# A change to a kernel

A Trainium2 kernel in Tile for eight cores. Each change is traced through the code before it is run; then its result is given, and at the end why.

## The inputs

From the reference program:

~~~python
kernel_name = 'mk_flamingo_gated_d1_seqx_r4_95759a'
_drawn_inputs = setup_float32
def setup_float32(seed: int=0):
    np.random.seed(seed)
    _w = jnp.asarray
    def _rec_inputs():
        import jax
        import jax.numpy as jnp
        _rk = jax.random.key(0)
        x = 7.22e-05 + 1 * jax.random.normal(jax.random.fold_in(_rk, 1), (16, 128, 512), jnp.float32)
        _lenS = 128 - jax.random.randint(jax.random.fold_in(_rk, 7), (16,), 0, max(1, 128 // 4) + 1, jnp.int32)
        _lenS2 = 128 - jax.random.randint(jax.random.fold_in(_rk, 8), (16,), 0, max(1, 128 // 4) + 1, jnp.int32)
        _ctx_2048P = jax.random.normal(jax.random.fold_in(_rk, 11), (16, 16, 512), jnp.float32)
        _ctx_2048c = jax.random.dirichlet(jax.random.fold_in(_rk, 511), 0.3 * jnp.ones((16,), jnp.float32), (16, 128))
        _ctx_2048t = jnp.einsum('bsk,bkd->bsd', _ctx_2048c, _ctx_2048P)
        _ctx_2048t = _ctx_2048t * jax.lax.rsqrt(jnp.mean(jnp.square(_ctx_2048t)) + 1e-12) * 0.953939
        ctx_2048 = 4.13588e-05 + 0.999923 * (_ctx_2048t + 0.3 * jax.random.normal(jax.random.fold_in(_rk, 611), (16, 128, 512), jnp.float32))
        _g = jax.random.normal(jax.random.fold_in(_rk, 9001), (2, 1), jnp.float32)
        _g = jnp.sign(_g) * jnp.maximum(jnp.abs(_g), 1.0) + (_g == 0) * 1.0
        g_xattn = _g[0]
        g_ffn = _g[1]
        return (x, ctx_2048, g_xattn, g_ffn)
    x, ctx_2048, g_xattn, g_ffn = _rec_inputs()
    def _L0_xattn_setup():
        import jax, jax.numpy as jnp
        import numpy as np
        N_HEAD = 8
        key = jax.random.key(0)
        k1, k2, k3 = jax.random.split(key, 3)
        b, d, m = (4, 256, 512)
        c, n = (256, 512)
        q = jax.random.normal(k1, (b, d, m), dtype=jnp.float32)
        k = jax.random.normal(k2, (d // d * b, d, n), dtype=jnp.float32).reshape(b, d, n)
        v = jax.random.normal(k3, (b, c, n), dtype=jnp.float32)
        return {'q': q, 'k': k, 'v': v}
    _L0_xattn_all = _L0_xattn_setup()
    _L0_xattn_in = {k: v for k, v in _L0_xattn_all.items() if k in ()}
    del _L0_xattn_all
    def _L0_ffn_setup():
        import jax, jax.numpy as jnp
        import numpy as np
        B, S, H, E = (4, 512, 512, 8)
        key = jax.random.key(0)
        k_x, k_wg, k_w, k_b = jax.random.split(key, 4)
        x = jax.random.normal(k_x, (B, S, H), dtype=jnp.float32)
        wg = jax.random.normal(k_wg, (H, E), dtype=jnp.float32) * (1.0 / np.sqrt(H))
        W = jax.random.normal(k_w, (E, H, H), dtype=jnp.float32) * (1.0 / np.sqrt(H))
        b = jax.random.normal(k_b, (E, H), dtype=jnp.float32) * 0.01
        return {'x': x, 'wg': wg, 'W': W, 'b': b}
    _L0_ffn_all = _L0_ffn_setup()
    _L0_ffn_in = {k: v for k, v in _L0_ffn_all.items() if k in ('wg', 'W', 'b')}
    del _L0_ffn_all
    return {'x': x, 'ctx_2048': ctx_2048, 'g_xattn': g_xattn, 'g_ffn': g_ffn, 'L0_ffn_wg': _L0_ffn_in['wg'], 'L0_ffn_W': _L0_ffn_in['W'], 'L0_ffn_b': _L0_ffn_in['b']}
def setup_float32(seed=0):
    import zlib
    import numpy as np
    out = dict(_drawn_inputs(seed))
    spreads = {}
    factors = {'L0_ffn_b': 8.0}
    for name, (base, spread) in spreads.items():
        noise = np.random.default_rng([zlib.crc32(name.encode()), seed]).standard_normal(out[name].shape)
        drawn = base * np.exp(spread * noise) if base else spread * noise
        out[name] = jnp.asarray(drawn.astype(out[name].dtype))
    for name, factor in factors.items():
        out[name] = (out[name] * factor).astype(out[name].dtype)
    return out
def setup_inputs():
    return {k: jnp.asarray(v).astype(jnp.bfloat16) for k, v in setup_float32(0).items()}
~~~

## The kernel

This version passes the check below.

~~~python
import concourse.bass as bass
from concourse import mybir
from concourse.masks import make_identity
ALU = mybir.AluOpType
ACTF = mybir.ActivationFunctionType
AX = mybir.AxisListType
BF = mybir.dt.bfloat16
F32 = mybir.dt.float32
U32 = mybir.dt.uint32
GROUPS = [list(range(8))]
SHARD = ("core_a", "core_b", "hbm")
def input_shard_spec():
    return {
        "x": (SHARD, None, None),
        "ctx_2048": (SHARD, None, None),
        "L0_ffn_W": (SHARD, None, None),
    }
def kernel(tc, ins, outs):
    nc = tc.nc
    x, ctx = ins["x"], ins["ctx_2048"]
    W, wg, bias = ins["L0_ffn_W"], ins["L0_ffn_wg"], ins["L0_ffn_b"]
    gx, gf = ins["g_xattn"], ins["g_ffn"]
    out = outs[0]
    V, G, S, T = nc.vector, nc.gpsimd, nc.scalar, nc.tensor
    with (
        tc.sbuf_pool(name="const", bufs=1) as cp,
        tc.sbuf_pool(name="work", bufs=2) as wp,
        tc.sbuf_pool(name="probs", bufs=3) as pp,
        tc.psum_pool(name="ps_s3", bufs=1) as ps3,
        tc.psum_pool(name="ps_s2", bufs=1) as ps2,
        tc.psum_pool(name="ps_a", bufs=1) as psa,
        tc.psum_pool(name="ps_o", bufs=1) as pso,
        tc.psum_pool(name="ps_x", bufs=1) as psx,
    ):
        x0 = [cp.tile([128, 512], BF, name=f"x0{b}") for b in range(2)]
        kk = [cp.tile([128, 512], BF, name=f"kk{b}") for b in range(2)]
        wsb = cp.tile([128, 4, 512], BF, name="wsb")
        wgs = cp.tile([128, 4, 8], BF, name="wgs")
        bsb = cp.tile([40, 512], BF, name="bsb")
        th_in = cp.tile([128, 2], BF, name="th_in")
        th = cp.tile([128, 2], F32, name="th")
        nc.sync.dma_start(out=x0[0][:], in_=x[0])
        S.dma_start(out=kk[0][:], in_=ctx[0])
        nc.sync.dma_start(out=wsb[:], in_=W[0].rearrange("(c p) h -> p c h", p=128))
        S.dma_start(out=x0[1][:], in_=x[1])
        S.dma_start(out=kk[1][:], in_=ctx[1])
        nc.sync.dma_start(out=wgs[:], in_=wg.rearrange("(c p) e -> p c e", p=128))
        nc.sync.dma_start(out=bsb[32:40, :], in_=bias[:, :])
        nc.sync.dma_start(out=th_in[:, 0:1], in_=gx[None, :].to_broadcast([128, 1]))
        xT = [cp.tile([128, 4, 128], BF, name=f"xT{b}") for b in range(2)]
        vT = [cp.tile([128, 4, 8, 17], BF, name=f"vT{b}") for b in range(2)]
        qh = [[cp.tile([128, 512], BF, name=f"qh{b}{p}") for p in range(2)] for b in range(2)]
        dummy = cp.tile([128, 1], F32, name="dummy")
        pidx = cp.tile([128, 1], mybir.dt.int32, name="pidx")
        par_i = cp.tile([128, 1], mybir.dt.int32, name="par_i")
        mpar = cp.tile([128, 2], F32, name="mpar")
        nhalf = cp.tile([128, 1], F32, name="nhalf")
        ident = cp.tile([128, 128], BF, name="ident")
        avg = cp.tile([128, 128], BF, name="avg")
        sel = cp.tile([8, 8, 128], BF, name="sel")
        iota8 = cp.tile([128, 8], F32, name="iota8")
        def consts():
            V.memset(dummy[:], 0.0)
            S.activation(dummy[:], dummy[:], ACTF.Exp)
            G.iota(pidx[:], pattern=[[0, 1]], base=0, channel_multiplier=1)
            G.memset(nhalf[:], -0.5)
            make_identity(nc, ident[:])
            for b in range(2):
                V.memset(vT[b][:, :, :, 16:17], 1.0)
            V.memset(avg[:], 1.0 / 512)
            V.tensor_scalar(par_i[:], pidx[:], 4, 1, ALU.logical_shift_right, ALU.bitwise_and)
            V.tensor_copy(mpar[:, 1:2], par_i[:])
            V.tensor_scalar(mpar[:, 0:1], mpar[:, 1:2], -1.0, 1.0, ALU.mult, ALU.add)
        def consts2():
            G.dma_start(out=th_in[:, 1:2], in_=gf[None, :].to_broadcast([128, 1]))
            G.iota(
                iota8[:], pattern=[[1, 8]], base=0, channel_multiplier=0, allow_small_or_imprecise_dtypes=True
            )
            G.memset(sel[:], 0.0)
            G.affine_select(
                out=sel[:], in_=sel[:], pattern=[[-1, 8], [0, 128]], compare_op=ALU.not_equal,
                fill=1.0, base=0, channel_multiplier=1,
            )
        def rstd_of(dst, var_ap, n):
            ve = wp.tile([128, 1], F32, name="ve")
            V.tensor_scalar(ve[:n], var_ap, 1e-5, None, ALU.add)
            G.tensor_tensor(dst, ve[:n], nhalf[:n], ALU.pow)
        stat = {}
        def prep(b):
            st = wp.tile([128, 6], F32, name="bnst")
            V.bn_stats(st[:], x0[b][:])
            ag = cp.tile([128, 2], F32, name=f"bnag{b}")
            V.bn_aggr(ag[:], st[:])
            rs = wp.tile([128, 1], F32, name="rs")
            rstd_of(rs[:], ag[:, 1:2], 128)
            rm = cp.tile([128, 2], F32, name=f"rm{b}")
            V.tensor_scalar(rm[:], mpar[:], rs[:], None, ALU.mult)
            stat[b] = (ag, rm)
        def prep_q(b, p):
            ag, rm = stat[b]
            V.tensor_scalar(qh[b][p][:], x0[b][:], ag[:, 0:1], rm[:, p : p + 1], ALU.subtract, ALU.mult)
        def tr_v(b):
            tv = psx.tile([128, 4, 128], BF, name="xx")
            for c in range(4):
                T.transpose(tv[:, c], kk[b][:, c * 128 : (c + 1) * 128], ident[:])
            V.tensor_copy(vT[b][:, :, :, 0:16], tv[:].rearrange("p c (h r) -> p c h r", h=8))
        def tr_x(b):
            tx = psx.tile([128, 4, 128], BF, name="xx")
            for c in range(4):
                T.transpose(tx[:, c], x0[b][:, c * 128 : (c + 1) * 128], ident[:])
            V.tensor_copy(xT[b][:], tx[:])
        wT = cp.tile([128, 4, 512], BF, name="wT")
        wall = cp.tile([128, 8, 2048], BF, name="wall")
        def w_tr(c):
            tw = psx.tile([128, 512], BF, name="xx")
            for o in range(4):
                T.transpose(tw[:, o * 128 : (o + 1) * 128], wsb[:, o, c * 128 : (c + 1) * 128], ident[:])
            V.tensor_copy(wT[:, c], tw[:])
        def w_gather():
            with tc.collective(replica_groups=GROUPS, shared_outs=[wall[:]], sems=1) as cc:
                inc = cc.remote_dma_broadcast_einops(
                    wall[:], wT[:].rearrange("p c o -> p (c o)"), remote_sem=cc.sems[0], repeat="R p f -> S p R f"
                )
                cc.wait_inc(cc.sems[0], inc, acquire=[wall[:]])
        items = [(2 * b + p, c, j) for b in range(2) for p in range(2) for c in range(4) for j in range(4)]
        units, i = [], 0
        while i < 64:
            n = 3 if len(units) % 2 == 0 else 2
            units.append(items[i : i + n])
            i += n
        acc = {}
        def qk_exp(u):
            its = units[u]
            n = 3 if u % 2 == 0 else 2
            sp = (ps3 if u % 2 == 0 else ps2).tile([128, n, 512], F32, name=f"s{n}")
            for k, (g, c, j) in enumerate(its):
                b, p = g // 2, g % 2
                T.matmul(
                    sp[:, k], lhsT=kk[b][32 * j : 32 * j + 32, c * 128 : (c + 1) * 128],
                    rhs=qh[b][p][32 * j : 32 * j + 32, :], start=True, stop=True,
                )
            pr = pp.tile([128, n, 512], BF, name=f"p{n}")
            S.activation(pr[:, : len(its)], sp[:, : len(its)], ACTF.Exp, scale=0.25)
            return pr
        def pv(pr, k, g, c, j):
            b, p = g // 2, g % 2
            if c == 0 and j == 0:
                acc[g] = psa.tile([128, 4, 4, 17], F32, name="acc")
            for mc in range(4):
                T.matmul(
                    acc[g][:, mc, j], lhsT=pr[:, k, mc * 128 : (mc + 1) * 128], rhs=vT[b][:, c, 2 * j + p],
                    start=(c == 0 and j == 0 and mc == 0), stop=(c == 3 and j == 3 and mc == 3),
                    skip_group_check=True,
                )
        def act_tiles(nm, dt):
            return [cp.tile([128, 4, 128], dt, name=f"{nm}{b}") for b in range(2)]
        x1T, x1b = act_tiles("x1T", F32), act_tiles("x1b", BF)
        xh, xl, sq = act_tiles("xh", BF), act_tiles("xl", BF), act_tiles("sq", BF)
        def part(t, p):
            return t[:].rearrange("p a (j q r) -> p q a j r", j=4, q=2)[:, p]
        def post_attn(g):
            b, p = g // 2, g % 2
            a = acc[g]
            rec = wp.tile([128, 4, 4], F32, name="rec")
            V.reciprocal(rec[:], a[:, :, :, 16])
            at = wp.tile([128, 4, 4, 16], F32, name="at")
            V.scalar_tensor_tensor(
                at[:].rearrange("p a j r -> p (a j) r"), a[:, :, :, 0:16].rearrange("p a j r -> p (a j) r"),
                th[:, 0:1], rec[:].rearrange("p a j -> p (a j)").unsqueeze(2).to_broadcast([128, 16, 16]),
                ALU.mult, ALU.mult,
            )
            V.tensor_tensor(part(x1T[b], p), at[:], part(xT[b], p), ALU.add)
            V.tensor_copy(part(x1b[b], p), part(x1T[b], p))
        def center(g):
            b, p = g // 2, g % 2
            m = psx.tile([128, 4, 16], F32, name="xx")
            for mc in range(4):
                T.matmul(m[:], lhsT=avg[:], rhs=part(x1b[b], p)[:, mc], start=mc == 0, stop=mc == 3)
            xc = wp.tile([128, 4, 4, 16], F32, name="xc")
            V.tensor_tensor(xc[:], part(x1T[b], p), m[:].unsqueeze(1).to_broadcast([128, 4, 4, 16]), ALU.subtract)
            V.tensor_copy(part(xh[b], p), xc[:])
            V.tensor_tensor(part(xl[b], p), xc[:], part(xh[b], p), ALU.subtract)
            V.tensor_tensor(part(sq[b], p), part(xh[b], p), part(xh[b], p), ALU.mult)
        def ffn(b):
            n = 128
            tail = b == 1
            center(2 * b + 1)
            yield 150, 1700, False
            lg = psx.tile([n, 9], F32, name="xx")
            for mc in range(4):
                T.matmul(lg[:, 0:8], lhsT=xh[b][:, mc], rhs=wgs[:, mc], start=mc == 0, stop=False, skip_group_check=True)
                T.matmul(lg[:, 0:8], lhsT=xl[b][:, mc], rhs=wgs[:, mc], start=False, stop=False, skip_group_check=True)
            for mc in range(4):
                T.matmul(lg[:, 8:9], lhsT=sq[b][:, mc], rhs=avg[:, 0:1], start=False, stop=mc == 3, skip_group_check=True)
            rs = wp.tile([n, 1], F32, name="rs2")
            rstd_of(rs[:], lg[:, 8:9], n)
            ls = wp.tile([n, 8], F32, name="ls")
            V.tensor_copy(ls[:], lg[:, 0:8])
            mx = wp.tile([n, 8], F32, name="mx")
            V.max(mx[:], ls[:])
            mi = wp.tile([n, 8], U32, name="mi")
            V.max_index(mi[:], mx[:], ls[:])
            mif = wp.tile([n, 1], F32, name="mif")
            V.tensor_copy(mif[:], mi[:, 0:1])
            nm = wp.tile([n, 1], F32, name="nm")
            V.tensor_scalar(nm[:], mx[:, 0:1], rs[:], -1.0, ALU.mult, ALU.mult)
            ex = wp.tile([n, 8], F32, name="ex")
            sm = wp.tile([n, 1], F32, name="sm")
            S.activation(ex[:], ls[:], ACTF.Exp, bias=nm[:], scale=rs[:], accum_out=sm[:])
            gt = wp.tile([n, 1], F32, name="gt")
            V.reciprocal(gt[:], sm[:])
            V.tensor_tensor(gt[:], gt[:], th[:n, 1:2], ALU.mult)
            cc = wp.tile([n, 40], BF, name="cc")
            V.memset(cc[:], 0.0)
            V.tensor_scalar(cc[:, 32:40], iota8[:n], mif[:], gt[:], ALU.is_equal, ALU.mult)
            V.tensor_scalar(cc[:, 0:8], cc[:, 32:40], rs[:], None, ALU.mult)
            yield 350, 2500, False
            ct = psx.tile([40, n], BF, name="xx")
            T.transpose(ct[:], cc[:], ident[:n, :n])
            cs = wp.tile([40, n], BF, name="cs")
            V.tensor_copy(cs[:], ct[:])
            yield 80, 400, False
            xm = wp.tile([128, 8, 4, n], BF, name="xm")
            for h in range(2):
                mp = psx.tile([128, 4, n], F32, name="xx")
                for e in range(4):
                    T.matmul(mp[:, e], lhsT=sel[:, h * 4 + e], rhs=cs[0:8], start=True, stop=True)
                ms = wp.tile([128, 4, n], BF, name="ms")
                if tail:
                    S.copy(ms[:], mp[:])
                else:
                    V.tensor_copy(ms[:], mp[:])
                for e in range(4):
                    V.tensor_tensor(
                        xm[:, h * 4 + e], xh[b][:],
                        ms[:, e].unsqueeze(1).to_broadcast([128, 4, n]), ALU.mult
                    )
                yield 500, 800, False
            ov = out.rearrange("(r b) t f -> b t r f", b=2)[b]
            pieces = [(0, 512)] if b == 0 else [(0, 256), (256, 512)]
            ys = []
            for lo, hi in pieces:
                f = hi - lo
                if not tail:
                    o = pso.tile([128, 512], F32, name="o")
                elif lo == 0:
                    o = ps2.tile([128, 2, 512], F32, name="s2")[:, 0, 0:f]
                else:
                    o = ps3.tile([128, 3, 512], F32, name="s3")[:, 0, 0:f]
                for mc in range(lo // 128, hi // 128):
                    T.matmul(
                        o[:, mc * 128 - lo : mc * 128 - lo + 128], lhsT=x1b[b][:, mc], rhs=ident[:],
                        start=mc == lo // 128, stop=False, skip_group_check=True,
                    )
                T.matmul(
                    o[:, 0:f], lhsT=cs[32:40], rhs=bsb[32:40, lo:hi],
                    start=False, stop=False, skip_group_check=True,
                )
                yield 600, 0, True
                for e in range(8):
                    for mc in range(4):
                        T.matmul(
                            o[:, 0:f], lhsT=xm[:, e, mc], rhs=wall[:, e, mc * 512 + lo : mc * 512 + hi],
                            start=False, stop=e == 7 and mc == 3, skip_group_check=True,
                        )
                        yield f * 0.52 + 16, 0, True
                y = cp.tile([128, f], BF, name=f"y{b}{lo}")
                if tail:
                    hf = f // 2
                    S.copy(y[:, 0:hf], o[:, 0:hf])
                    V.tensor_copy(y[:, hf:f], o[:, hf:f])
                else:
                    V.tensor_copy(y[:], o[:, 0:f])
                ys.append((y, lo, hi))
            evs = [cp.tile([128, 8, hi - lo], BF, name=f"ev{b}{lo}") for _, lo, hi in ys]
            with tc.collective(replica_groups=GROUPS, shared_outs=[ev[:] for ev in evs], sems=len(ys)) as cc2:
                incs = [
                    cc2.remote_dma_broadcast_einops(ev[:], y[:], remote_sem=sem, repeat="R p f -> S p R f")
                    for ev, (y, lo, hi), sem in zip(evs, ys, cc2.sems)
                ]
                for ev, (y, lo, hi), sem, inc in zip(evs, ys, cc2.sems, incs):
                    cc2.wait_inc(sem, inc, acquire=[ev[:]])
                    nc.sync.dma_start(out=ov[:, :, lo:hi], in_=ev[:])
            yield 0, 0, True
        class Task:
            def __init__(self, gen, ready):
                self.gen, self.ready, self.bulk = gen, ready, False
        back = []
        now = 0.0
        def run_back(budget):
            used = 0.0
            while True:
                for t in list(back):
                    if t.ready <= now + used and (not t.bulk or used < budget):
                        break
                else:
                    return used
                try:
                    cost, delay, t.bulk = next(t.gen)
                    used += cost
                    t.ready = now + used + delay
                except StopIteration:
                    back.remove(t)
        def once(fn, cost):
            fn()
            yield cost, 0, False
        PE, ACT, DVE, POOL = (
            mybir.EngineType.PE, mybir.EngineType.Activation, mybir.EngineType.DVE, mybir.EngineType.Pool,
        )
        nu = len(units)
        prs, pend = {}, []
        bulk_on = False
        with tc.manual_schedule(engines={PE, ACT, DVE, POOL}):
            consts()
            prep(0)
            prep_q(0, 0)
            tr_v(0)
            consts2()
            prs[0] = qk_exp(0)
            w_tr(0)
            prs[1] = qk_exp(1)
        with tc.manual_schedule(engines={PE, ACT}):
            back += [Task(once(lambda c=c: w_tr(c), 450), c * 1000) for c in range(1, 4)]
            back.append(Task(once(w_gather, 0), 4001))
            prep_q(0, 1)
            prep(1)
            back.append(Task(once(lambda: tr_x(0), 450), 5000))
            for p in range(2):
                prep_q(1, p)
            back.append(Task(once(lambda: tr_v(1), 450), 8000))
            back.append(Task(once(lambda: tr_x(1), 450), 10000))
            for u in range(nu + 3):
                t_exp, t_pe = 0.0, 0.0
                if u < nu:
                    t_exp = len(units[u]) * 427 + 50
                if u + 1 < nu and u + 1 not in prs:
                    prs[u + 1] = qk_exp(u + 1)
                    t_pe += 480 if bulk_on else 645
                if u == 4:
                    S.activation(th[:], th_in[:], ACTF.Tanh)
                if 1 <= u <= nu:
                    pend += [(prs[u - 1], k, it) for k, it in enumerate(units[u - 1])]
                hold = False
                while pend and not hold:
                    pr, k, it = pend.pop(0)
                    pv(pr, k, *it)
                    t_pe += 108
                    if it[1] == 3 and it[2] == 3:
                        post_attn(it[0])
                        hold = True
                        if it[0] % 2 == 0:
                            back.append(Task(once(lambda g=it[0]: center(g), 150), now + 2500))
                        else:
                            back.append(Task(ffn(it[0] // 2), now + 2200))
                bulk_on = any(t.bulk for t in back)
                bg = run_back(max(t_exp - t_pe, 500 if bulk_on else 0))
                now += max(t_exp, t_pe + bg)
            while back:
                if run_back(200) == 0:
                    now += 100
~~~

## The check

Each version is built for the chip and then run in the instruction-level simulator with its race detector on. The run must end, and the outputs must be finite and agree with the reference within bounds. A version can fail by a data race, a semaphore race, a deadlock, NaN or inf, wrong values, a read of memory that it has not written, or a refusal by the build. The simulator fills memory that was never written with NaN and refuses most reads of bytes that still belong to an earlier tile. Tile gives a tile its slot at its first write; tiles of one tag take their slots in the order in which the code first writes them, while other ready work may be reordered; a deadlock over slots is found when the kernel is built. The race detector takes semaphore waits and drains, with what follows from them, as order. Queue order serves between TensorE's matmuls and transposes, except in the row-tile case below; on another engine it does not order a compute instruction's write after an earlier compute instruction's read, whatever the distance. It also counts as data races, when nothing orders them, two engines on one PSUM bank and 32-partition quadrant, reads included; two matmuls from different row tiles of one tiling mode into one bank and quadrant; and two Pool instructions in which different Q7 cores both read or both write the same 16 partitions, the cores being counted from each operand's start partition. A wait on an engine's compute instruction covers its earlier compute instructions. Most reads of SBUF or PSUM bytes last written under another tensor's name are refused, padding included.

## Change 1, to the kernel above

~~~diff
--- before.py
+++ after.py
@@ -1,3 +1,4 @@
+import math
 import concourse.bass as bass
 from concourse import mybir
 from concourse.masks import make_identity
@@ -58,6 +59,7 @@
         ident = cp.tile([128, 128], BF, name="ident")
         avg = cp.tile([128, 128], BF, name="avg")
         sel = cp.tile([8, 8, 128], BF, name="sel")
+        ebase = cp.tile([128, 1], F32, name="ebase")
         iota8 = cp.tile([128, 8], F32, name="iota8")
         def consts():
             V.memset(dummy[:], 0.0)
@@ -68,11 +70,11 @@
             for b in range(2):
                 V.memset(vT[b][:, :, :, 16:17], 1.0)
             V.memset(avg[:], 1.0 / 512)
+            V.memset(ebase[:], math.e)
             V.tensor_scalar(par_i[:], pidx[:], 4, 1, ALU.logical_shift_right, ALU.bitwise_and)
             V.tensor_copy(mpar[:, 1:2], par_i[:])
             V.tensor_scalar(mpar[:, 0:1], mpar[:, 1:2], -1.0, 1.0, ALU.mult, ALU.add)
         def consts2():
-            G.dma_start(out=th_in[:, 1:2], in_=gf[None, :].to_broadcast([128, 1]))
             G.iota(
                 iota8[:], pattern=[[1, 8]], base=0, channel_multiplier=0, allow_small_or_imprecise_dtypes=True
             )
@@ -81,6 +83,7 @@
                 out=sel[:], in_=sel[:], pattern=[[-1, 8], [0, 128]], compare_op=ALU.not_equal,
                 fill=1.0, base=0, channel_multiplier=1,
             )
+            G.dma_start(out=th_in[:, 1:2], in_=gf[None, :].to_broadcast([128, 1]))
         def rstd_of(dst, var_ap, n):
             ve = wp.tile([128, 1], F32, name="ve")
             V.tensor_scalar(ve[:n], var_ap, 1e-5, None, ALU.add)
@@ -202,11 +205,17 @@
             V.max_index(mi[:], mx[:], ls[:])
             mif = wp.tile([n, 1], F32, name="mif")
             V.tensor_copy(mif[:], mi[:, 0:1])
-            nm = wp.tile([n, 1], F32, name="nm")
-            V.tensor_scalar(nm[:], mx[:, 0:1], rs[:], -1.0, ALU.mult, ALU.mult)
             ex = wp.tile([n, 8], F32, name="ex")
             sm = wp.tile([n, 1], F32, name="sm")
-            S.activation(ex[:], ls[:], ACTF.Exp, bias=nm[:], scale=rs[:], accum_out=sm[:])
+            if tail:
+                nm = wp.tile([n, 1], F32, name="nm")
+                V.tensor_scalar(nm[:], mx[:, 0:1], rs[:], -1.0, ALU.mult, ALU.mult)
+                S.activation(ex[:], ls[:], ACTF.Exp, bias=nm[:], scale=rs[:], accum_out=sm[:])
+            else:
+                df = wp.tile([n, 8], F32, name="df")
+                V.tensor_scalar(df[:], ls[:], mx[:, 0:1], rs[:], ALU.subtract, ALU.mult)
+                G.tensor_tensor(ex[:], ebase[:n].to_broadcast([n, 8]), df[:], ALU.pow)
+                V.reduce_sum(sm[:], ex[:], axis=AX.X)
             gt = wp.tile([n, 1], F32, name="gt")
             V.reciprocal(gt[:], sm[:])
             V.tensor_tensor(gt[:], gt[:], th[:n, 1:2], ALU.mult)
@@ -221,7 +230,7 @@
             V.tensor_copy(cs[:], ct[:])
             yield 80, 400, False
             xm = wp.tile([128, 8, 4, n], BF, name="xm")
-            for h in range(2):
+            def masks(h):
                 mp = psx.tile([128, 4, n], F32, name="xx")
                 for e in range(4):
                     T.matmul(mp[:, e], lhsT=sel[:, h * 4 + e], rhs=cs[0:8], start=True, stop=True)
@@ -232,12 +241,12 @@
                     V.tensor_copy(ms[:], mp[:])
                 for e in range(4):
                     V.tensor_tensor(
-                        xm[:, h * 4 + e], xh[b][:],
-                        ms[:, e].unsqueeze(1).to_broadcast([128, 4, n]), ALU.mult
+                        xm[:, h * 4 + e], xh[b][:], ms[:, e].unsqueeze(1).to_broadcast([128, 4, n]), ALU.mult
                     )
-                yield 500, 800, False
+            masks(0)
+            yield 400, 900, False
             ov = out.rearrange("(r b) t f -> b t r f", b=2)[b]
-            pieces = [(0, 512)] if b == 0 else [(0, 256), (256, 512)]
+            pieces = [(0, 512)] if b == 0 else [(0, 384), (384, 512)]
             ys = []
             for lo, hi in pieces:
                 f = hi - lo
@@ -253,10 +262,12 @@
                         start=mc == lo // 128, stop=False, skip_group_check=True,
                     )
                 T.matmul(
-                    o[:, 0:f], lhsT=cs[32:40], rhs=bsb[32:40, lo:hi],
-                    start=False, stop=False, skip_group_check=True,
+                    o[:, 0:f], lhsT=cs[32:40], rhs=bsb[32:40, lo:hi], start=False, stop=False, skip_group_check=True
                 )
-                yield 600, 0, True
+                if lo == 0:
+                    yield 700, 500, False
+                    masks(1)
+                    yield 400, 0, True
                 for e in range(8):
                     for mc in range(4):
                         T.matmul(
@@ -285,76 +296,113 @@
         class Task:
             def __init__(self, gen, ready):
                 self.gen, self.ready, self.bulk = gen, ready, False
-        back = []
-        now = 0.0
-        def run_back(budget):
-            used = 0.0
-            while True:
-                for t in list(back):
-                    if t.ready <= now + used and (not t.bulk or used < budget):
-                        break
-                else:
-                    return used
-                try:
-                    cost, delay, t.bulk = next(t.gen)
-                    used += cost
-                    t.ready = now + used + delay
-                except StopIteration:
-                    back.remove(t)
         def once(fn, cost):
             fn()
             yield cost, 0, False
+        back = []
+        def step_back(t, bulk_ok):
+            for task in list(back):
+                if task.ready > t or (task.bulk and not bulk_ok):
+                    continue
+                try:
+                    cost, delay, task.bulk = next(task.gen)
+                except StopIteration:
+                    back.remove(task)
+                    return 0.0
+                task.ready = t + cost + delay
+                return cost
+            return None
         PE, ACT, DVE, POOL = (
             mybir.EngineType.PE, mybir.EngineType.Activation, mybir.EngineType.DVE, mybir.EngineType.Pool,
         )
         nu = len(units)
-        prs, pend = {}, []
-        bulk_on = False
+        prs, pend, exp_end = {}, [], {}
+        state = {"pe": 0.0, "hold": 0.0}
+        def add(fn, cost, ready):
+            back.append(Task(once(fn, cost), ready))
+        def qk_step(u):
+            warm = any(t.bulk for t in back)
+            prs[u] = qk_exp(u)
+            state["pe"] += 480 if warm else 645
+            exp_end[u] = max(exp_end.get(u - 1, 0.0), state["pe"] + 200) + len(units[u]) * 427 + 50
+        def pv_step():
+            while pend:
+                pr, k, it = pend[0]
+                if it[1] == 0 and it[2] == 0 and state["pe"] < state["hold"]:
+                    break
+                pend.pop(0)
+                pv(pr, k, *it)
+                state["pe"] += 105
+                if it[1] == 3 and it[2] == 3:
+                    g = it[0]
+                    post_attn(g)
+                    state["hold"] = state["pe"] + 800
+                    if g % 2 == 0:
+                        add(lambda: center(g), 150, state["pe"] + (1700 if g == 0 else 6500))
+                    else:
+                        back.append(Task(ffn(g // 2), state["pe"] + 1700))
+        def settle():
+            while back:
+                for task in back:
+                    task.ready = 0.0
+                state["pe"] += step_back(state["pe"], True)
+        def fill(until, least):
+            n = 0
+            while back and (state["pe"] + 100 < until or n < least):
+                c = step_back(state["pe"], True)
+                if c is None:
+                    if least and not any(t.bulk for t in back):
+                        least = 0
+                    if state["pe"] + 100 >= until:
+                        break
+                    state["pe"] += 50
+                else:
+                    n += c > 0
+                    state["pe"] += c
+        def unit_step(u):
+            if u > 0:
+                bulk = any(t.bulk for t in back)
+                fill(exp_end.get(u - 1, exp_end[min(u - 1, nu - 1)]), 1 if bulk else 0)
+                state["pe"] = max(state["pe"], exp_end[u - 1] + 150 if u <= nu else 0)
+            if u + 1 < nu:
+                qk_step(u + 1)
+            if u == 4:
+                S.activation(th[:], th_in[:], ACTF.Tanh)
+            if 1 <= u <= nu:
+                pend.extend((prs[u - 1], k, it) for k, it in enumerate(units[u - 1]))
+            pv_step()
+        def w_chain():
+            for c in range(4):
+                w_tr(c)
+                yield 430, 700, False
+            w_gather()
+            yield 0, 0, False
+        def late_prep():
+            prep(1)
+            for p in range(2):
+                prep_q(1, p)
         with tc.manual_schedule(engines={PE, ACT, DVE, POOL}):
             consts()
             prep(0)
             prep_q(0, 0)
             tr_v(0)
+            qk_step(0)
+            unit_step(0)
             consts2()
-            prs[0] = qk_exp(0)
-            w_tr(0)
-            prs[1] = qk_exp(1)
+            back.append(Task(w_chain(), 0))
+            add(lambda: (prep_q(0, 1), late_prep()), 0, 1500)
+            add(lambda: tr_x(0), 430, 4500)
+            for u in range(1, 6):
+                unit_step(u)
+            settle()
         with tc.manual_schedule(engines={PE, ACT}):
-            back += [Task(once(lambda c=c: w_tr(c), 450), c * 1000) for c in range(1, 4)]
-            back.append(Task(once(w_gather, 0), 4001))
-            prep_q(0, 1)
-            prep(1)
-            back.append(Task(once(lambda: tr_x(0), 450), 5000))
-            for p in range(2):
-                prep_q(1, p)
-            back.append(Task(once(lambda: tr_v(1), 450), 8000))
-            back.append(Task(once(lambda: tr_x(1), 450), 10000))
-            for u in range(nu + 3):
-                t_exp, t_pe = 0.0, 0.0
-                if u < nu:
-                    t_exp = len(units[u]) * 427 + 50
-                if u + 1 < nu and u + 1 not in prs:
-                    prs[u + 1] = qk_exp(u + 1)
-                    t_pe += 480 if bulk_on else 645
-                if u == 4:
-                    S.activation(th[:], th_in[:], ACTF.Tanh)
-                if 1 <= u <= nu:
-                    pend += [(prs[u - 1], k, it) for k, it in enumerate(units[u - 1])]
-                hold = False
-                while pend and not hold:
-                    pr, k, it = pend.pop(0)
-                    pv(pr, k, *it)
-                    t_pe += 108
-                    if it[1] == 3 and it[2] == 3:
-                        post_attn(it[0])
-                        hold = True
-                        if it[0] % 2 == 0:
-                            back.append(Task(once(lambda g=it[0]: center(g), 150), now + 2500))
-                        else:
-                            back.append(Task(ffn(it[0] // 2), now + 2200))
-                bulk_on = any(t.bulk for t in back)
-                bg = run_back(max(t_exp - t_pe, 500 if bulk_on else 0))
-                now += max(t_exp, t_pe + bg)
+            add(lambda: tr_v(1), 430, 8000)
+            add(lambda: tr_x(1), 430, 10000)
+            for u in range(6, nu + 1):
+                unit_step(u)
+            while pend:
+                state["pe"] = max(state["pe"], state["hold"])
+                pv_step()
             while back:
-                if run_back(200) == 0:
-                    now += 100
+                c = step_back(state["pe"], True)
+                state["pe"] += 50 if c is None else c
~~~

### Trace

1. Hunks in order.
- `import math`, `ebase` [128,1] F32 in `cp`, and `V.memset(ebase[:], math.e)` in `consts`.
- `consts2`: the Pool DMA into `th_in[:, 1:2]` moves after the `sel` fill.
- `ffn`: for b=0 the softmax becomes `df`, a Pool `pow` and `V.reduce_sum`. For b=1 it stays as it was.
- `masks(h)` becomes a function. `masks(1)` moves into the piece loop, after the opening matmuls of `o`.
- Tail pieces become (0,384) and (384,512).
- The scheduler is rewritten: `step_back`, `fill`, `settle`, `unit_step`, `w_chain`, `late_prep`. Units 0 to 5 and all weight work now lie in the block that orders all four engines.

2. Space. `ebase` and `df` cost a few dozen bytes per partition. The tail `y` tiles hold 384+128 columns against 256+256, and the `ev` tiles likewise, so their sums stay. PSUM is 3+2+1+1+1 = 8 banks as before. No growth matters.

3. Is the Pool `pow` legal and right? `ebase[:n].to_broadcast([n, 8])`, `df` and `ex` are all SBUF fp32 starting at partition 0, so no PSUM operand reaches Pool, and every core serves its own 16 partitions. `rstd_of` already uses `ve ** nhalf`, so the operand order gives e**df. `df = (ls - mx) * rs` has two F32 pointer scalars, which the Trainium skill requires to share a dtype. The largest entry is e**0 = 1, and `sm` is at least 1. This equals the former Exp with bias `-mx*rs` and scale `rs`; the values hold.

4. Is `th` complete before use? The `gf` DMA is in `consts2`, emitted before unit 1. The Tanh is at `u == 4`. The first reader is `post_attn(0)`, after item 15, which lies in unit 6 (items 15, 16, 17) and so is handled in `unit_step(7)`. The writers precede it, and Tile supplies the waits.

5. Unit 6 holds items 16 and 17, which read `qh[0][1]`, and `qk_step(6)` runs inside `unit_step(5)`, before `settle()`. Is `prep_q(0, 1)` emitted by then? `qk_step(0)` leaves pe=645, exp_end[0]=845+1331=2176. `qk_step(1)` leaves pe=1290, exp_end[1]=3080. In `unit_step(1)`, `fill(2176, 0)` runs `w_tr(0)`: pe=1720, with the chain next ready at 2420. The prep task has ready 1500, so it runs next: `prep_q(0,1)`, `prep(1)` and `prep_q(1,0/1)`. That is four units early, which closes it.

6. Continuing: unit 3 runs `w_tr(1)` at pe 4141, unit 5 runs `w_tr(2)` at 6467, leaving pe 7938 after its pv. `settle()` zeroes ready times each round, so `step_back` cannot return None. It runs `w_tr(3)`, `w_gather`, then `tr_x(0)`. Thus `wall` and `xT[0]` are emitted before `post_attn(0)` and before any ffn.

7. Could that first block deadlock now that `w_gather` sits where Pool is ordered too? Its source `wT` is written by the four V copies emitted earlier. Each core emits the same order, and nothing earlier on Pool depends on `wall`. The printed order makes no cycle. Each `xx` tile is written and drained within one uninterrupted function body or generator segment, so one slot suffices.

8. `vT[1]` is first read at item 32 (last of unit 12, pv no earlier than unit 13). After `settle`, pe=8798. Unit 6 ends at 9653. Unit 7 reaches `post_attn(0)` at 10403, sets hold 11203 and center(0) ready 12103. exp_end[7]=9643+904=10547, so in unit 8 `10403+100 < 10547` and `tr_v(1)` (ready 8000) runs, leaving pe 10833. Unit 11 starts near 13843 against exp_end[10]=14204, so `tr_x(1)` runs there; `post_attn(2)` comes in unit 19. Both precede their readers.

9. Does the hold break leave a probs slot starved? In unit 7 items 16 and 17 stay in `pend`; in unit 8 pe is 11478 after `qk_step(9)`, above 11203, so they go. Three slots per tag cover six units, so a lag of one or two units is absorbed. The end loop lifts pe to hold, so `pend` empties.

10. Is center(2) emitted before ffn(1) reads `xh[1]`? Let X be pe when group 2 ends in unit 19; center(2) is ready at X+6500. `qk_step(20)` preceded the three pv items, so exp_end[20] is at least X-315+200+1331 = X+1216. Units 21 to 25 add 904+1331+904+1331+477 = 4947, so exp_end[25] is at least X+6163. The last item ends no earlier than +255, X+6418, and ffn(1) is ready 1700 later, X+8118. center(2) stands earlier in `back` and is ready first, so it runs first. center(0) precedes ffn(0) likewise. `lambda: center(g)` binds `g` of one `pv_step` call, which cannot end two groups, as they are 16 items apart.

11. Does `fill` end? A None result adds 50 or breaks; when `least` is 1 with no bulk task, it is set to 0. Bulk steps have positive cost and raise `n`. The last trip `unit_step(26)` uses exp_end[25], which exists, and issues no new qk.

12. `masks(1)`: `xm[:, 4:8]` is written before the loop over `e`, because `lo == 0` is the first piece for both b. `mp` sits in the `xx` bank and `o` in another, so the `start=True` of the masks clears nothing in `o`. The Trainium skill confines that clearing to the output's own bank and quadrants.

13. Tail pieces: (0,384) uses `mc` 0..2 in an `s2` bank, 1536 bytes; (384,512) uses `mc` 3 in an `s3` bank with `mc*128-lo` = 0. The `wall` columns are `mc*512+lo:mc*512+hi`. All exps precede these tiles in program order, since ffn(1) starts after the last pv. `S.copy` and `V.tensor_copy` read one bank, but Tile serialises same-bank pairs of two engines.

14. Weighing. Every moved producer stands before its reader in the hand-run order, and the new Pool operands are legal. The riskiest new access is `qk_exp(6)` reading `qh[0][1]` ahead of `settle()`, closed by `add(lambda: (prep_q(0, 1), late_prep()), 0, 1500)` being picked up in unit 1. The remaining doubt is the collective inside the Pool-ordered block. A pass is expected.

Verdict before the run: it passes the check (chance of passing: 82 in 100).

### Result

The version passed the check.

## Why change 1 passed

A near version read memory that it had not written, or went out of bounds:

~~~text
concourse.bass_interp.WorkerFailure: Worker process crashed during simulation: 1 (exit code 1), 2 (exit code 1), 3 (exit code 1), 4 (exit code 1), 5 (exit code 1), 6 (exit code 1), 7 (exit code 1), 8 (exit code 1)
Worker 1 raised RuntimeError: Attempt to read data for sbuf tensor wall_154 (id: 34) accessed memory that's uninitialized
(The other workers' errors are in this exception's `raised`, and on stderr.)
~~~

From that version to this one:

~~~diff
--- before.py
+++ after.py
@@ -344,6 +344,7 @@
         def settle():
             while back:
-                if step_back(1e9, True) is None:
-                    break
+                for task in back:
+                    task.ready = 0.0
+                state["pe"] += step_back(state["pe"], True)
         def fill(until, least):
             n = 0
~~~

The order most easily broken is `w_gather()` before the `ffn` matmuls that read `rhs=wall[:, e, mc * 512 + lo : mc * 512 + hi]`. By hand, `w_chain` has run `w_tr(0)` to `w_tr(2)` when `settle()` is reached, at pe 7938.

In the near version `step_back(1e9, True)` runs `w_tr(3)` and sets `task.ready = t + cost + delay`, which is 1e9+430+700. The next call runs `tr_x(0)`; the one after finds both tasks later than 1e9, gets None and breaks. `w_gather` therefore stays in `back`, unready until pe passes 1e9, while `ffn(0)` and `ffn(1)` become ready far sooner and read `wall`. The message names that buffer: `wall_154` … `uninitialized`.

In this version `task.ready = 0.0` is set for every task before each step, and `step_back(state["pe"], True)` always finds one. `w_tr(3)` and `w_gather` are thus emitted, and the chain leaves `back`, before unit 6.

The rule comes from the code and the message: a read is ordered after a write only if the code emits the write first. The `acquire=[wall[:]]` of `wait_inc` does not hold this core's earlier reads, so a gather emitted after them does not protect them.

On a chip. No chip run of this version is shown, and a pass in the simulator leaves that open.

The trace in hindsight. The forecast was right. Step 6 decided it: `settle()` zeroes the ready times, so `w_tr(3)` and `w_gather` are emitted before any `ffn`. Recounting gives its 4141, 6467 and 7938, and likewise the numbers of steps 5, 8 (the 8798 after `settle()` among them) and 10.

Step 11 is false in "Bulk steps have positive cost": the last one is `yield 0, 0, True`, cost 0. `fill` still ends, since the next call removes that task.

Step 14 ranked `qk_exp(6)` as the riskiest read; the near run shows that the read of `wall` was what actually broke. Step 14 left a doubt on the collective inside the Pool-ordered block; the pass settles that doubt for the simulator, as it does the Pool `pow` of step 3.

To carry over. When a hand-written emission scheduler drains queued generators, run the drain by hand with the ready time that each step writes back, and check that the task producing a shared buffer is finished, not merely started, before any reader is emitted.
